# Cross-attention block followed by a routed mixture-of-experts feed-forward layer

A Trainium2 kernel in raw Bass, and a series of changes to it. Each change is traced through the code, then its result is given.

The kernel first runs attention over pairs of batch rows and then a gated feed-forward layer over experts, token chunks and weight halves. Each engine has its own instruction stream in the block: the sync engine issues the loads, Pool forms the low parts of context and weights and the normalisation terms, the scalar engine makes the high parts and activations, the vector engine handles statistics, residuals and other low parts, and the tensor engine multiplies. Operands are split into a high and a low `fp32r` part, and `three` lists three of the four products for `accumulate` to sum. Buffers such as `ctx_nat`, `mv2`, `rstd2`, `st_hi` and `hs` are reused from pair to pair or step to step, so counting semaphores order producers and consumers on different engines. The last pairs of attention are interleaved by hand with the first feed-forward steps.

## The inputs

The reference program's inputs, by name, type and shape:

~~~text
x: float32 [16, 112, 256]
ctx_1024: float32 [16, 375, 256]
L0_xattn_Wq: float32 [256, 256]
L0_xattn_bq: float32 [256]
L0_xattn_Wk: float32 [256, 256]
L0_xattn_bk: float32 [256]
L0_xattn_Wv: float32 [256, 256]
L0_xattn_bv: float32 [256]
L0_ffn_w_router: float32 [256, 8]
L0_ffn_w_gating: float32 [256, 8]
L0_ffn_w_gate: float32 [8, 256, 1024]
L0_ffn_w_up: float32 [8, 256, 1024]
L0_ffn_w_down: float32 [8, 1024, 256]
~~~

## The kernel

This version passes the check below. Parts that the changes do not touch are left out, as marked.

~~~python
import concourse.bass as bass
from concourse import mybir
from contextlib import ExitStack
def xattn_ffn_kernel(nc, x, ctx, wq, bq, wk, bk, wv, bv, w_router, w_gating, w_gate, w_up, w_down, out):
    fp32, fp32r = mybir.dt.float32, mybir.dt.float32r
    ALU, ACT, AX = mybir.AluOpType, mybir.ActivationFunctionType, mybir.AxisListType
    B, TQ, D = x.shape
    TK = ctx.shape[1]
    E, _, F = w_gate.shape
    P = 128
    DK = D // P
    KT = 3
    KP = TK // KT
    SK = TK + TK % 2
    PAIRS = B // 2
    TP = 2 * TQ
    T = B * TQ
    CH = 4
    TC = T // CH
    BC = B // CH
    HALVES = 2
    FH = F // HALVES
    FT = FH // P
    STEPS = HALVES * CH * FT
    LAG = 2
    HS = 4
    EARLY = 2 * FT
    SCALE = float(D) ** -0.5
    EPS = 1e-5
    TEMP = 0.1
    DMA = 16
    x_v = x.rearrange("b q d -> q b d")
    out_v = out.rearrange("b q d -> q b d")
    ctx_v = ctx.rearrange("(n two) (p t) d -> n p two (t d)", two=2, t=KT)
    gate_v = w_gate.rearrange("e (k p) (h f) -> e h p k f", p=P, h=HALVES)
    up_v = w_up.rearrange("e (k p) (h f) -> e h p k f", p=P, h=HALVES)
    down_v = w_down.rearrange("e (h t p) d -> e h p t d", p=P, h=HALVES)
    cw_dram = nc.dram_tensor("cw_dram", (E, T), fp32).ap()
    es = ExitStack()
    with es:
        def sb(name, shape, dt=fp32):
            return es.enter_context(nc.sbuf_tensor(name, shape, dt))
        def sem(name):
            return es.enter_context(nc.semaphore(name))
        def at_least(engine, semaphore, count):
            if not isinstance(count, int) or count > 0:
                engine.wait_ge(semaphore, count)
        ident = sb("ident", [P, P])
# ... lines 49 to 65 left out
        wr_hi = sb("wr_hi", [P, DK, 2 * E], fp32r)
        wr_lo = sb("wr_lo", [P, DK, 2 * E], fp32r)
        xs = sb("xs", [TQ, B, D])
        h_in_hi = sb("h_in_hi", [P, DK, T], fp32r)
        h_in_lo = sb("h_in_lo", [P, DK, T], fp32r)
        w_raw = sb("w_raw", [P, 3, DK * FH])
        w_hi = sb("w_hi", [P, HALVES, 3, DK * FH], fp32r)
        w_lo = sb("w_lo", [P, HALVES, 3, DK * FH], fp32r)
        cn_hi, cn_lo = [w[0:KP, HALVES - 1, :, :].rearrange("p a n -> p (a n)")[:, 0:4 * KT * D]
                        .rearrange("p (s b t d) -> p s b t d", s=2, b=2, t=KT) for w in (w_hi, w_lo)]
        ct_hi = sb("ct_hi", [P, 2, DK, SK], fp32r)
        ct_lo = sb("ct_lo", [P, 2, DK, SK], fp32r)
        shared = sb("shared", [P, 4 * KT * D])
        ctx_nat = shared[0:KP, :].rearrange("p (s b n) -> p s b n", s=2, b=2)
        xt_hi = sb("xt_hi", [P, DK, TP], fp32r)
        xt_lo = sb("xt_lo", [P, DK, TP], fp32r)
        q_hi = sb("q_hi", [P, DK, TP], fp32r)
        q_lo = sb("q_lo", [P, DK, TP], fp32r)
        at_hi = sb("at_hi", [P, DK, TP], fp32r)
        at_lo = sb("at_lo", [P, DK, TP], fp32r)
        pt_hi = sb("pt_hi", [KP, 2, KT, TQ], fp32r)
        pt_lo = sb("pt_lo", [KP, 2, KT, TQ], fp32r)
        st_hi = sb("st_hi", [P, DK, TP], fp32r)
        st_lo = sb("st_lo", [P, DK, TP], fp32r)
        bn1 = sb("bn1", [TQ, B, 6])
        mv1 = sb("mv1", [TQ, B, 2])
# ... lines 92 to 98 left out
        neg_top = sb("neg_top", [TQ, 2])
        mass = sb("mass", [TQ, 2])
        inv_mass = sb("inv_mass", [TQ, 2])
        logits = sb("logits", [TQ, B, 2 * E])
        lg = sb("lg", [TQ, B * 2, E])
        lg_f = lg[:, :, :].rearrange("p b e -> p (b e)")
        lg_top = sb("lg_top", [TQ, B * 2])
        lg_sum = sb("lg_sum", [TQ, B * 2])
        cw = sb("cw", [TQ, B, E])
        cw_sum = sb("cw_sum", [TQ, B])
        cw_t = sb("cw_t", [TQ, E, B])
        cw_rows = sb("cw_rows", [P, TQ])
        cw_all = shared[:, 0:T]
        acc = sb("acc", [P, DK, T])
        acc_f = acc[:, :, :].rearrange("p k t -> p (k t)")
        ctx_raw = acc_f[0:KP, 0:2 * KT * D].rearrange("p (b n) -> p b n", b=2)
        at0 = 2 * KT * D
        xn = acc_f[0:TQ, at0:at0 + 2 * D].rearrange("p (b n) -> p b n", b=2)
        at0 += 2 * D
        probs = acc_f[0:TQ, at0:at0 + 2 * TK].rearrange("p (b n) -> p b n", b=2)
        at0 += 2 * TK
        mix = acc_f[0:TQ, at0:at0 + 2 * D].rearrange("p (b n) -> p b n", b=2)
        part = sb("part", [P, 2, DK, TC])
        part_f = part[:, :, :, :].rearrange("p s k t -> p (s k t)")
        q_prod = part_f[0:TQ, 5 * D:7 * D].rearrange("p (b n) -> p b n", b=2)
# ... lines 124 to 133 left out
        ps = es.enter_context(nc.psum_tensor("ps", [P, 8, 512], fp32))
        ps_x = ps[:, 0, 0:DK * TP].rearrange("p (k t) -> p k t", k=DK)
        ps_c = ps[:, 1:3, 0:TK]
        ps_s = [ps[0:TQ, 3 + b, 0:SK] for b in range(2)]
        ps_p = [ps[0:KP, 5 + b, 0:KT * TQ].rearrange("p (t q) -> p t q", t=KT) for b in range(2)]
        ps_a = ps[0:TQ, 6, :].rearrange("p (b n) -> p b n", b=2)
        ps_at = ps[:, 6, 0:DK * TP].rearrange("p (k t) -> p k t", k=DK)
# ... lines 141 to 153 left out
        ps_y = [ps[0:TQ, 4 + 2 * i:6 + 2 * i, :] for i in range(2)]
        x_parts = [sem(f"x_part{i}") for i in range(4)]
        weights_in, biases_in, router_in = [sem("wq_in"), sem("wk_in")], sem("biases_in"), sem("router_in")
        wv_in, bv_in = sem("wv_in"), sem("bv_in")
# ... lines 158 to 185 left out
        def inside(p):
            return not isinstance(p, int) or 0 <= p < PAIRS
        def three(w_high, w_low, m_high, m_low):
            return [(w_high, m_high), (w_high, m_low), (w_low, m_high)]
        def accumulate(dst, passes, first=True, last=True):
            for i, (w, m) in enumerate(passes):
                ins = nc.tensor.matmul(dst, w, m, start=first and i == 0, stop=last and i == len(passes) - 1)
            return ins
        def low(dst, src, high):
            return nc.vector.tensor_tensor(dst, src, high.bitcast(fp32), ALU.subtract)
        def half_weights(parts, half):
            gate = parts[:, half, 0, :].rearrange("p (k f) -> p k f", k=DK)
            up = parts[:, half, 1, :].rearrange("p (k f) -> p k f", k=DK)
            down = parts[:, half, 2, :].rearrange("p (t d) -> p t d", t=FT)
            return gate, up, down
        pieces = [(i, slice(j * 512, (j + 1) * 512)) for i in range(3) for j in range(DK * FH // 512)]
        block = es.enter_context(nc.Block())
        @block.sync
        def _(sp):
            for i, src in enumerate((wq, wk)):
                sp.dma_start(wqk_raw[i], src.rearrange("(k p) n -> p k n", p=P)).then_inc(weights_in[i], DMA)
            sp.dma_start(xs[:, 0:2, :], x_v[:, 0:2, :]).then_inc(x_parts[0], DMA)
            with nc.allow_non_contiguous_dma("a few short rows"):
                for i, src in enumerate((bq, bk)):
                    sp.dma_start(b_raw[:, i, :], src.rearrange("(k p) -> p k", p=P)).then_inc(biases_in, DMA)
            sp.dma_start(ctx_raw, ctx_v[0]).then_inc(ctx_in, DMA)
            sp.dma_start(xs[:, 2:4, :], x_v[:, 2:4, :]).then_inc(x_parts[1], DMA)
            sp.dma_start(bv_all, bv[None, :].broadcast_to((TQ, D))).then_inc(bv_in, DMA)
            sp.dma_start(wv_raw, wv.rearrange("(k p) n -> p k n", p=P)).then_inc(wv_in, DMA)
            with nc.allow_non_contiguous_dma("a few short rows"):
                for i, src in enumerate((w_router, w_gating)):
                    sp.dma_start(wr_raw[:, :, i * E:(i + 1) * E], src.rearrange("(k p) n -> p k n", p=P)).then_inc(router_in, DMA)
            sp.dma_start(xs[:, 4:8, :], x_v[:, 4:8, :]).then_inc(x_parts[2], DMA)
            def load_ctx(p):
                sp.wait_ge(ct_ready, 2 * p)
                sp.dma_start(ctx_raw, ctx_v[p]).then_inc(ctx_in, DMA)
            def load_nat(p):
                at_least(sp, nat_in, DMA * p)
                at_least(sp, cn_lo_done, 2 * (p - 1))
                sp.dma_start(ctx_nat[:, bass.ds(p % 2, 1)], ctx_v[p].rearrange("p (s b) n -> p s b n", s=1)).then_inc(nat_in, DMA)
            def keep_input(p):
                sp.wait_ge(st_hi_done, p + 1)
                sp.wait_ge(st_lo_done, p + 1)
                sp.dma_start(h_in_hi[:, :, bass.ds(p * TP, TP)].bitcast(fp32), st_hi[:, :, :].bitcast(fp32)).then_inc(h_in_done, DMA)
                sp.dma_start(h_in_lo[:, :, bass.ds(p * TP, TP)].bitcast(fp32), st_lo[:, :, :].bitcast(fp32)).then_inc(h_in_done, DMA)
            def load_weights(e, half):
                at_least(sp, w_done, 2 * e + half)
                for i, v in enumerate((gate_v, up_v)):
                    sp.dma_start(w_raw[:, i, :].rearrange("p (k f) -> p k f", k=DK), v[e, half]).then_inc(w_in, DMA)
                sp.dma_start(w_raw[:, 2, :].rearrange("p (t d) -> p t d", t=FT), down_v[e, half]).then_inc(w_in, DMA)
            def load_cw(e, c):
                sp.dma_start(cw_all[:, c * TC:(c + 1) * TC],
                             cw_dram[e, c * TC:(c + 1) * TC][None, :].broadcast_to((P, TC))).then_inc(cw_in[c], DMA)
            load_nat(0)
            sp.dma_start(xs[:, 8:B, :], x_v[:, 8:B, :]).then_inc(x_parts[3], DMA)
            load_ctx(1)
            load_nat(1)
            load_weights(0, 0)
            load_ctx(2)
            load_nat(2)
            load_ctx(3)
            load_nat(3)
            with sp.Fori(2, PAIRS - 2) as p:
                load_ctx(p + 2)
                load_nat(p + 2)
                keep_input(p - 2)
            load_weights(0, 1)
            for p in range(PAIRS - 4, PAIRS):
                keep_input(p)
            sp.wait_ge(cw_rows_done, 1)
            sp.dma_start(cw_dram.rearrange("e (b t) -> (e b) t", t=TQ), cw_rows[:, :]).then_inc(cw_stored, DMA)
            sp.wait_ge(cw_stored, DMA)
            for c in range(CH):
                load_cw(0, c)
            with sp.Fori(0, E - 1) as e:
                load_weights(e + 1, 0)
                load_weights(e + 1, 1)
                for c in range(CH):
                    sp.wait_ge(part_done, 2 * CH * e + CH + c + 1)
# ... lines 265 to 268 left out
            sp.wait_ge(stored, DMA * CH)
        @block.gpsimd
        def _(pool):
            nc.gpsimd.memset(ident[:], 0.0).then_inc(zeros_set, 1)
            nc.gpsimd.memset(eps_c[:], EPS)
            nc.gpsimd.memset(power_c[:], -0.5)
            nc.gpsimd.memset(zero_c[:], 0.0)
            nc.gpsimd.memset(ones[:], 1.0)
            if SK > TK:
                for t in (ct_hi, ct_lo):
                    nc.gpsimd.memset(t[:, :, :, TK:SK].bitcast(fp32), 0.0)
            pool.wait_ge(zeros_set, 1)
            nc.gpsimd.affine_select(out=ident[:], in_=ident[:], compare_op=ALU.not_equal, fill=1.0, base=0,
                                    pattern=[[-1, P]], channel_multiplier=1).then_inc(consts_set, 1)
            pool.wait_ge(consts_set, 1)
            def norm_terms(mv, var, root, shift, bias, n, steps, done):
                nc.gpsimd.tensor_tensor(var, mv[:, :, 1], eps_c[:, 0:n], ALU.add).then_inc(norm_step, 1)
                pool.wait_ge(norm_step, steps + 1)
                nc.gpsimd.tensor_tensor(root, var, power_c[:, 0:n], ALU.pow).then_inc(norm_step, 1)
                pool.wait_ge(norm_step, steps + 2)
                nc.gpsimd.tensor_tensor(shift, mv[:, :, 0], root, ALU.mult).then_inc(norm_step, 1)
                pool.wait_ge(norm_step, steps + 3)
                nc.gpsimd.tensor_tensor(bias, zero_c[:, 0:n], shift, ALU.subtract).then_inc(done, 1)
            def norm2_terms(p, steps):
                pool.wait_ge(stats2_done, p + 1)
                norm_terms(mv2[:], var2[:], rstd2[:], shift2[:], bias2[:], 2, steps, bias2_done)
            def low_ctx(p):
                for b in range(2):
                    pool.wait_ge(cn_hi_done, 2 * p + b + 1)
                    nc.gpsimd.tensor_tensor(cn_lo[:, bass.ds(p % 2, 1), b, :, :], ctx_nat[:, bass.ds(p % 2, 1), b, :].rearrange("p s (t d) -> p s t d", t=KT),
                                            cn_hi[:, bass.ds(p % 2, 1), b, :, :].bitcast(fp32), ALU.subtract).then_inc(cn_lo_done, 1)
            def add_bv(p):
                pool.wait_ge(xn_done, p + 1)
                for b in range(2):
                    rows = xs[:, bass.ds(2 * p + b, 1), :]
                    ins = nc.gpsimd.tensor_tensor(rows, rows, bv_all[:, None, :], ALU.add)
                ins.then_inc(bv_added, 1)
            def low_weights(e, half, some=pieces):
                n = 2 * e + half
                pool.wait_ge(w_hi_done if some[-1] == pieces[-1] else w_hi_begun, n + 1)
                for i, s in some:
                    ins = nc.gpsimd.tensor_tensor(w_lo[:, half, i, s], w_raw[:, i, s], w_hi[:, half, i, s].bitcast(fp32), ALU.subtract)
                if some[-1] == pieces[-1]:
                    ins.then_inc(w_done, 1)
            def pair(p):
                if inside(p - 2):
                    norm2_terms(p - 2, 3 * (p + 2))
                if inside(p + 1):
                    add_bv(p + 1)
                if inside(p):
                    low_ctx(p)
            def norm1_terms(i, rows, stats):
                pool.wait_ge(stats1_done, stats)
                norm_terms(mv1[:, rows], var1[:, rows], rstd1[:, rows], shift1[:, rows], bias1[:, rows],
                           rows.stop - rows.start, 3 * i, bias1_done)
            norm1_terms(0, slice(0, 2), 1)
            norm1_terms(1, slice(2, 4), 2)
            norm1_terms(2, slice(4, 8), 4)
            pool.wait_ge(bv_in, DMA)
            add_bv(0)
            pair(0)
            low_weights(0, 0, pieces[:3])
            pair(1)
            norm1_terms(3, slice(8, B), 6)
            norm2_terms(0, 12)
            low_weights(0, 0, pieces[3:])
            add_bv(3)
            low_ctx(2)
            with pool.Fori(3, PAIRS - 2) as p:
                pair(p)
            for p in range(PAIRS - 2, PAIRS + 2):
                pair(p)
            def add_part(k, c):
                pool.wait_ge(part_done, k + 1)
                at_least(pool, acc_done, k - 2 * CH + 1)
                a = acc[:, :, c * TC:(c + 1) * TC]
                nc.gpsimd.tensor_tensor(a, a, part[:, c % 2, :, :], ALU.add).then_inc(acc_done, 1)
            def expert(e, first=False, last=False):
                if not first:
                    add_part(2 * CH * e - 1, CH - 1)
                low_weights(e, 1)
                if not first:
                    for c in range(CH):
                        add_part(2 * CH * e + c, c)
                if not last:
                    low_weights(e + 1, 0)
                for c in range(CH - 1):
                    add_part(2 * CH * e + CH + c, c)
# ... lines 357 to 361 left out
        def _(sc):
            def norm1(p):
                for b in range(2):
                    i = bass.ds(2 * p + b, 1)
                    ins = nc.scalar.activation(xn[:, b, :], xs[:, i, :], ACT.Identity, bias=bias1[:, i], scale=rstd1[:, i])
                ins.then_inc(xn_done, 1)
            def norm2(p):
                sc.wait_ge(bias2_done, p + 1)
                for b in range(2):
                    ins = nc.scalar.activation(xn2[:, b, :], xs[:, bass.ds(2 * p + b, 1), :], ACT.Identity,
                                               bias=bias2[:, b:b + 1], scale=rstd2[:, b:b + 1])
                ins.then_inc(xn2_done, 1)
            def xt_high(p):
                sc.wait_ge(xt_ready, p + 1)
                nc.scalar.copy(xt_hi[:], ps_x).then_inc(xt_hi_done, 1)
            def ct_high(p, b):
                sc.wait_ge(ct_ready, 2 * p + b + 1)
                nc.scalar.copy(ct_hi[:, b, :, 0:TK], ps_c).then_inc(ct_hi_done, 1)
            def q_high(p):
                sc.wait_ge(q_ready, p + 1)
                for j in range(DK):
                    ins = nc.scalar.activation(q_hi[:, j, :], ps_x[:, j, :], ACT.Identity, bias=qbias[:, j:j + 1])
                ins.then_inc(q_hi_done, 1)
            def exponentials(p):
                sc.wait_ge(neg_top_done, p + 1)
                for b in range(2):
                    nc.scalar.activation(probs[:, b, :], ps_s[b][:, 0:TK], ACT.Exp, bias=neg_top[:, b:b + 1],
                                         accum_out=mass[:, b:b + 1]).then_inc(probs_done, 1)
            def pt_high(p, b):
                sc.wait_ge(pt_ready, 2 * p + b + 1)
                nc.scalar.copy(pt_hi[:, b, :, :], ps_p[b]).then_inc(pt_hi_done, 1)
            def normalise(p):
                sc.wait_ge(mix_ready, p + 1)
                sc.wait_ge(mass_inverted, p + 1)
                for b in range(2):
                    ins = nc.scalar.activation(mix[:, b, :], ps_a[:, b, :], ACT.Identity, scale=inv_mass[:, b:b + 1])
                ins.then_inc(mix_done, 1)
            def at_high(p):
                sc.wait_ge(at_ready, p + 1)
                nc.scalar.copy(at_hi[:], ps_at).then_inc(at_hi_done, 1)
            def st_high(p):
                sc.wait_ge(x2t_ready, p + 1)
                at_least(sc, h_in_done, 2 * DMA * p)
                nc.scalar.copy(st_hi[:], ps_x2).then_inc(st_hi_done, 1)
            def cn_high(p):
                sc.wait_ge(nat_in, DMA * (p + 1))
                at_least(sc, mix_ready, p - 1)
                for b in range(2):
                    nc.scalar.copy(cn_hi[:, bass.ds(p % 2, 1), b, :, :],
                                   ctx_nat[:, bass.ds(p % 2, 1), b, :].rearrange("p s (t d) -> p s t d", t=KT)).then_inc(cn_hi_done, 1)
            def high_weights(e, half, some=pieces):
                n = 2 * e + half
                sc.wait_ge(w_in, 3 * DMA * (n + 1))
                at_least(sc, down_ready, CH * (n - 1))
                for i, s in some:
                    ins = nc.scalar.copy(w_hi[:, half, i, s], w_raw[:, i, s])
                ins.then_inc(w_hi_done if some[-1] == pieces[-1] else w_hi_begun, 1)
            def activate(e, s):
                n = STEPS * e + s
                sc.wait_ge(gate_ready, n + 1)
                at_least(sc, hid_done, n - 1)
                nc.scalar.activation(act[:, s % 2, :], ps_g[s % 2], ACT.Silu).then_inc(act_done, 1)
                sc.wait_ge(hid_done, n + 1)
                nc.scalar.copy(hs[:, 0, s % HS, :], hid[:, s % 2, :]).then_inc(hid_hi_done, 1)
# ... lines 426 to 438 left out
            norm1(1)
            ct_high(0, 1)
            sc.wait_ge(wv_in, DMA)
            nc.scalar.copy(wv_hi[:], wv_raw).then_inc(wv_hi_done, 1)
            sc.wait_ge(router_in, 2 * DMA)
            nc.scalar.copy(wr_hi[:], wr_raw[:]).then_inc(wv_hi_done, 1)
            def pair(p):
                if inside(p - 1):
                    pt_high(p - 1, 0)
                    pt_high(p - 1, 1)
                if inside(p + 1):
                    xt_high(p + 1)
                second = isinstance(p, int) and p == 1
                if inside(p) and not second:
                    cn_high(p)
                if inside(p + 1):
                    ct_high(p + 1, 0)
                if second:
                    cn_high(p)
                if inside(p - 2):
                    norm2(p - 2)
                if inside(p):
                    exponentials(p)
                if inside(p - 1):
                    normalise(p - 1)
                if inside(p + 1):
                    ct_high(p + 1, 1)
                if inside(p - 1):
                    at_high(p - 1)
                if inside(p - 1) and not inside(p - 2):
                    high_weights(0, 0, pieces[3:])
                if inside(p - 2):
                    st_high(p - 2)
                if not inside(p + 1):
                    activate(0, 0)
                if inside(p + 1):
                    q_high(p + 1)
                if not inside(p + 1):
                    activate(0, 1)
                if inside(p + 2):
                    sc.wait_ge(bias1_done, 4 if inside(p - 2) else 3)
                    sc.wait_ge(q_bk_done, p + 2)
                    norm1(p + 2)
            pair(0)
            high_weights(0, 0, pieces[:3])
            pair(1)
            with sc.Fori(2, PAIRS - 2) as p:
                pair(p)
            for p in range(PAIRS - 2, PAIRS):
                pair(p)
            last_pair = PAIRS - 1
            pt_high(last_pair, 0)
            pt_high(last_pair, 1)
            activate(0, 2)
            normalise(last_pair)
            at_high(last_pair)
            activate(0, 3)
            norm2(last_pair - 1)
            activate(0, 4)
            st_high(last_pair - 1)
            norm2(last_pair)
            st_high(last_pair)
            activate(0, 5)
            sc.wait_ge(cw_step, 2)
            lgv = lg[:, :, :].rearrange("p (b two) e -> p b two e", two=2)
            nc.scalar.activation(lgv[:, :, 0, :], lgv[:, :, 0, :], ACT.Exp)
            nc.scalar.activation(lgv[:, :, 1, :], lgv[:, :, 1, :], ACT.Exp, scale=1.0 / TEMP).then_inc(lg_exp, 1)
            activate(0, 6)
            activate(0, 7)
            def expert(e, first=False, last=False):
                for s in range(EARLY if first else 0, STEPS):
                    if s == (EARLY if first else LAG):
                        high_weights(e, 1)
                    if s == STEPS // 2 + LAG and not last:
                        high_weights(e + 1, 0)
                    activate(e, s)
# ... lines 515 to 519 left out
        def _(ve):
            def stats1(first, end):
                for b in range(first, end):
                    nc.vector.bn_stats(bn1[:, b, :], xs[:, b, :])
                nc.vector.drain()
                for b in range(first, end):
                    ins = nc.vector.bn_aggr(mv1[:, b, :], bn1[:, b, :])
                ins.then_inc(stats1_done, 1)
            def xt_low(p):
                ve.wait_ge(xt_hi_done, p + 1)
                low(xt_lo[:], ps_x, xt_hi[:]).then_inc(xt_lo_done, 1)
            def ct_low(p, b):
                ve.wait_ge(ct_hi_done, 2 * p + b + 1)
                low(ct_lo[:, b, :, 0:TK], ps_c, ct_hi[:, b, :, 0:TK]).then_inc(ct_lo_done, 1)
            def q_low(p):
                ve.wait_ge(q_hi_done, p + 1)
                for j in range(DK):
                    ins = nc.vector.scalar_tensor_tensor(q_lo[:, j, :], ps_x[:, j, :], qbias[:, j:j + 1],
                                                         q_hi[:, j, :].bitcast(fp32), ALU.add, ALU.subtract)
                ins.then_inc(q_lo_done, 1)
            def times_bk(p):
                nc.vector.drain()
                for b in range(2):
                    ins = nc.vector.tensor_tensor_reduce(q_prod[:, b, :], xn[:, b, :], v_row[:], 1.0, 0.0, ALU.mult, ALU.add,
                                                         accum_out=q_bk[:, b:b + 1])
                ins.then_inc(q_bk_done, 1)
# ... lines 546 to 555 left out
            def pt_low(p, b):
                ve.wait_ge(pt_hi_done, 2 * p + b + 1)
                low(pt_lo[:, b, :, :], ps_p[b], pt_hi[:, b, :, :]).then_inc(pt_lo_done, 1)
            def invert_mass(p):
                ve.wait_ge(probs_done, 2 * p + 2)
                nc.vector.reciprocal(inv_mass[:], mass[:]).then_inc(mass_inverted, 1)
            def at_low(p):
                ve.wait_ge(at_hi_done, p + 1)
                low(at_lo[:], ps_at, at_hi[:]).then_inc(at_lo_done, 1)
            def st_low(p):
                ve.wait_ge(st_hi_done, p + 1)
                low(st_lo[:], ps_x2, st_hi[:]).then_inc(st_lo_done, 1)
            def residual1(p):
                ve.wait_ge(o_ready, p + 1)
                ve.wait_ge(bv_added, p + 1)
                rows = xs[:, bass.ds(2 * p, 2), :]
                nc.vector.tensor_tensor(rows, rows, ps_o, ALU.add).then_inc(x1_done, 1)
            def stats2(p):
                nc.vector.drain()
                for b in range(2):
                    ins = nc.vector.bn_stats(bn2[:, b, :], xs[:, bass.ds(2 * p + b, 1), :])
                nc.vector.drain()
                for b in range(2):
                    ins = nc.vector.bn_aggr(mv2[:, b, :], bn2[:, b, :])
                ins.then_inc(stats2_done, 1)
            def keep_logits(p):
                ve.wait_ge(logits_ready, p + 1)
                nc.vector.tensor_copy(logits[:, bass.ds(2 * p, 2), :], ps_l).then_inc(logits_done, 1)
            def hidden(e, s):
                n = STEPS * e + s
                ve.wait_ge(act_done, n + 1)
                ve.wait_ge(up_ready, n + 1)
                at_least(ve, hid_hi_done, n - 1)
                nc.vector.tensor_tensor(hid[:, s % 2, :], act[:, s % 2, :], ps_u[s % 2], ALU.mult).then_inc(hid_done, 1)
                ve.wait_ge(hid_hi_done, n + 1)
                low(hs[:, 1, s % HS, :], hid[:, s % 2, :], hs[:, 0, s % HS, :]).then_inc(hid_lo_done, 1)
            nc.vector.memset(lg_f, 0.0).then_inc(lg_cleared, 1)
            ve.wait_ge(x_parts[0], DMA)
            stats1(0, 2)
            ve.wait_ge(biases_in, 2 * DMA)
            nc.vector.tensor_copy(b_split[:, :, :, 0], b_raw[:])
# ... lines 597 to 603 left out
            nc.vector.tensor_copy(bk_cols[:, :, :, :], b_split[:, 1, :, :, None].bitcast(fp32).broadcast_to((P, DK, 2, TQ))).then_inc(b_split_done, 1)
            ve.wait_ge(x_parts[1], DMA)
            stats1(2, 4)
            ve.wait_ge(m_hi_done, 1)
            nc.vector.scalar_tensor_tensor(m_lo[:], ps_m, SCALE, m_hi[:].bitcast(fp32), ALU.mult, ALU.subtract).then_inc(m_lo_done, 1)
# ... lines 609 to 616 left out
            times_bk(0)
            ve.wait_ge(x_parts[2], DMA)
            stats1(4, 6)
            q_low(0)
            stats1(6, 8)
            ct_low(0, 1)
            def pair(p):
                if inside(p - 1):
                    invert_mass(p - 1)
                    pt_low(p - 1, 0)
                    pt_low(p - 1, 1)
                if inside(p + 1):
                    xt_low(p + 1)
                if inside(p):
                    maxima(p)
                if inside(p + 1):
                    ct_low(p + 1, 0)
                    times_bk(p + 1)
                if inside(p - 1) and not inside(p - 2):
                    stats1(12, B)
                if inside(p - 1):
                    at_low(p - 1)
                if inside(p + 1):
                    ct_low(p + 1, 1)
                if inside(p - 2):
                    st_low(p - 2)
                if not inside(p + 1):
                    hidden(0, 0)
                if inside(p + 1):
                    q_low(p + 1)
                if not inside(p + 1):
                    hidden(0, 1)
                if inside(p - 1):
                    residual1(p - 1)
                if inside(p - 1) and inside(p + 1):
                    stats2(p - 1)
                if inside(p - 2):
                    keep_logits(p - 2)
            pair(0)
            ve.wait_ge(x_parts[3], DMA)
            stats1(8, 12)
            ve.wait_ge(wv_hi_done, 2)
            low(wv_lo[:], wv_raw, wv_hi[:]).then_inc(wv_lo_done, 1)
            low(wr_lo[:], wr_raw[:], wr_hi[:]).then_inc(wv_lo_done, 1)
            pair(1)
            with ve.Fori(2, PAIRS - 2) as p:
                pair(p)
            for p in range(PAIRS - 2, PAIRS):
                pair(p)
            last_pair = PAIRS - 1
            invert_mass(last_pair)
            pt_low(last_pair, 0)
            pt_low(last_pair, 1)
            hidden(0, 2)
            stats2(last_pair - 1)
            at_low(last_pair)
            hidden(0, 3)
            ve.wait_ge(xn2_done, last_pair)
            residual1(last_pair)
            stats2(last_pair)
            hidden(0, 4)
            st_low(last_pair - 1)
            keep_logits(last_pair - 1)
            st_low(last_pair)
            hidden(0, 5)
            keep_logits(last_pair)
            lv = logits[:, :, :].rearrange("p b (two e) -> p (b two) e", two=2)
            ve.wait_ge(logits_done, PAIRS)
            nc.vector.tensor_reduce(lg_top[:], lv, AX.X, ALU.max).then_inc(cw_step, 1)
            ve.wait_ge(cw_step, 1)
            nc.vector.tensor_tensor(lg[:], lv, lg_top[:, :, None].broadcast_to((TQ, 2 * B, E)), ALU.subtract).then_inc(cw_step, 1)
            ve.wait_ge(lg_exp, 1)
            nc.vector.tensor_reduce(lg_sum[:], lg[:], AX.X, ALU.add).then_inc(cw_step, 1)
            ve.wait_ge(cw_step, 3)
# ... lines 691 to 709 left out
            def expert(e, first=False, last=False):
                for s in range(EARLY if first else 0, STEPS + (LAG if last else 0)):
                    if s < STEPS:
                        hidden(e, s)
                    turn = 2 * FT if first and s == 2 * FT else s - 1 if s % FT == 1 and not (first and s in (1, FT + 1)) else None
                    if turn is not None:
                        i = 0 if s == 2 * FT else turn // FT - 1
                        k, c = 2 * CH * e + i, i % CH
                        ve.wait_ge(down_ready, k + 1)
                        ve.wait_ge(cw_in[c], DMA * ((e if i >= 0 else e - 1) + 1))
                        fresh = first and 0 <= i < CH
                        if not fresh:
                            at_least(ve, acc_done, k - 2 - CH + 1)
                        dst = acc[:, :, c * TC:(c + 1) * TC] if fresh else part[:, c % 2, :, :]
                        nc.vector.tensor_tensor(dst, ps_d[c % 2], cw_all[:, None, c * TC:(c + 1) * TC].broadcast_to((P, DK, TC)),
# ... lines 725 to 732 left out
            def residual2(c):
                ve.wait_ge(y_ready, c + 1)
                rows = xs[:, c * BC:(c + 1) * BC, :].rearrange("p (k b) d -> p k (b d)", k=DK)
                nc.vector.tensor_tensor(rows, rows, ps_y[c % 2], ALU.add).then_inc(y_done, 1)
# ... lines 737 to 742 left out
        def _(pe):
# ... lines 744 to 779 left out
            def mix_ctx(p):
                pe.wait_ge(pt_lo_done, 2 * p + 2)
                pe.wait_ge(cn_lo_done, 2 * p + 2)
                for b in range(2):
                    ins = accumulate(ps_a[:, b, :], [x for t in range(KT) for x in
                                                     three(pt_hi[:, b, t, :], pt_lo[:, b, t, :], cn_hi[:, p % 2, b, t, :], cn_lo[:, p % 2, b, t, :])])
                ins.then_inc(mix_ready, 1)
            def transpose_mix(p):
                pe.wait_ge(mix_done, p + 1)
                for b in range(2):
                    for k in range(DK):
                        ins = nc.tensor.transpose(ps_at[:, k, b * TQ:(b + 1) * TQ], mix[:, b, k * P:(k + 1) * P], ident[0:TQ, 0:TQ])
                ins.then_inc(at_ready, 1)
# ... lines 793 to 799 left out
            def transpose_norm2(p):
                pe.wait_ge(xn2_done, p + 1)
                at_least(pe, logits_done, p)
                for b in range(2):
                    for k in range(DK):
                        ins = nc.tensor.transpose(ps_x2[:, k, b * TQ:(b + 1) * TQ], xn2[:, b, k * P:(k + 1) * P], ident[0:TQ, 0:TQ])
                ins.then_inc(x2t_ready, 1)
            def route(p):
                pe.wait_ge(st_lo_done, p + 1)
                for b in range(2):
                    rows = slice(b * TQ, (b + 1) * TQ)
                    ins = accumulate(ps_l[:, b, :], [t for k in range(DK) for t in
                                                     three(st_hi[:, k, rows], st_lo[:, k, rows], wr_hi[:, k, :], wr_lo[:, k, :])])
                ins.then_inc(logits_ready, 1)
            def keep_busy(n):
                for _ in range(n):
                    nc.tensor.matmul(ps_idle, lg_f[:, 0:TQ], lg_f, start=True, stop=True)
# ... lines 817 to 844 left out
            def pair(p):
                if inside(p - 1):
                    transpose_probs(p - 1, 0)
                    transpose_probs(p - 1, 1)
                if not inside(p - 1):
                    scores(p, 0)
                if inside(p + 1):
                    transpose_norm(p + 1)
                if not inside(p - 1):
                    scores(p, 1)
                if inside(p - 1) and inside(p):
                    scores(p, 0)
                if inside(p + 1):
                    transpose_ctx(p + 1, 0)
                if inside(p - 1) and inside(p):
                    scores(p, 1)
                if inside(p - 1):
                    mix_ctx(p - 1)
                if not inside(p + 1):
                    gate_up(0, 0, first=True)
                if inside(p + 1):
                    transpose_ctx(p + 1, 1)
                if inside(p - 2):
                    transpose_norm2(p - 2)
                if inside(p - 1):
                    transpose_mix(p - 1)
                if inside(p + 1):
                    queries(p + 1)
                if not inside(p + 1):
                    pe.wait_ge(probs_done, 2 * PAIRS - 1)
                    gate_up(0, 1)
                if inside(p - 1):
                    if not inside(p - 2):
                        pe.wait_ge(wv_lo_done, 2)
                    values(p - 1)
                if inside(p - 2):
                    route(p - 2)
            def gate_up(e, s, first=False):
                n = STEPS * e + s
                half, c, f = s // (CH * FT), s // FT % CH, s % FT
                gate_hi, up_hi, _ = half_weights(w_hi, half)
                gate_lo, up_lo, _ = half_weights(w_lo, half)
                cols, toks = slice(f * P, (f + 1) * P), slice(c * TC, (c + 1) * TC)
                if s % (CH * FT) == 0:
                    pe.wait_ge(w_done, 2 * e + half + 1)
                if first and half == 0 and f == 0:
                    pe.wait_ge(h_in_done, 2 * DMA * PAIRS // CH * (c + 1))
                if first and s == EARLY:
                    pe.wait_ge(cw_rows_done, 1)
                at_least(pe, act_done, n - 1)
                accumulate(ps_g[s % 2], [t for k in range(DK) for t in
                                         three(gate_hi[:, k, cols], gate_lo[:, k, cols], h_in_hi[:, k, toks], h_in_lo[:, k, toks])]
                           ).then_inc(gate_ready, 1)
                at_least(pe, hid_done, n - 1)
                accumulate(ps_u[s % 2], [t for k in range(DK) for t in
                                         three(up_hi[:, k, cols], up_lo[:, k, cols], h_in_hi[:, k, toks], h_in_lo[:, k, toks])]
                           ).then_inc(up_ready, 1)
            def down(e, i, last=False):
                half, c, f, slot = i // (CH * FT) % HALVES, i // FT % CH, i % FT, i % HS
                _, _, down_hi = half_weights(w_hi, half)
                _, _, down_lo = half_weights(w_lo, half)
                pe.wait_ge(hid_lo_done, STEPS * e + i + 1)
                if f == 0:
                    at_least(pe, part_done, 2 * CH * e + i // FT - 1)
                    if last and half == HALVES - 1 and c >= 2:
                        pe.wait_ge(y_done, c - 1)
                for d in range(DK):
                    cols = slice(d * P, (d + 1) * P)
                    ins = accumulate(ps_d[c % 2][:, d, :],
                                     three(down_hi[:, f, cols], down_lo[:, f, cols], hs[:, 0, slot, :], hs[:, 1, slot, :]),
                                     first=f == 0, last=f == FT - 1)
                if f == FT - 1:
                    ins.then_inc(down_ready, 1)
# ... lines 918 to 924 left out
            def expert(e, first=False, last=False):
                for s in range(EARLY if first else 0, STEPS + (LAG if last else 0)):
                    if s < STEPS:
                        gate_up(e, s, first)
                    down(e, s - LAG, last)
                    if last and s >= STEPS // 2 + 2 * FT and s % FT == 0:
                        sum_rows((s - STEPS // 2) // FT - 2)
            pair(0)
            pair(1)
            with pe.Fori(2, PAIRS - 2) as p:
                pair(p)
            for p in range(PAIRS - 2, PAIRS):
                pair(p)
            last_pair = PAIRS - 1
            transpose_probs(last_pair, 0)
            gate_up(0, 2)
            transpose_probs(last_pair, 1)
            pe.wait_ge(probs_done, 2 * PAIRS)
            pe.wait_ge(pt_lo_done, 2 * PAIRS - 1)
            down(0, 0)
            mix_ctx(last_pair)
            down(0, 1)
            transpose_mix(last_pair)
            gate_up(0, 3)
            values(last_pair)
            gate_up(0, 4, first=True)
            transpose_norm2(last_pair - 1)
            down(0, 2)
            down(0, 3)
            route(last_pair - 1)
            transpose_norm2(last_pair)
            gate_up(0, 5)
            route(last_pair)
            gate_up(0, 6)
            gate_up(0, 7)
            pe.wait_ge(logits_done, PAIRS)
            down(0, 4)
            pe.wait_ge(cw_ready, 1)
            pe.wait_ge(act_done, EARLY - 1)
            nc.tensor.transpose(ps_cw, cw_t[:, :, :].rearrange("p e b -> p (e b)"), ident[0:TQ, 0:TQ]).then_inc(cw_rows_ready, 1)
            down(0, 5)
            expert(0, first=True)
# ... lines 967 to 970 left out
_INS = ['x', 'ctx_1024', 'L0_xattn_Wq', 'L0_xattn_bq', 'L0_xattn_Wk', 'L0_xattn_bk', 'L0_xattn_Wv', 'L0_xattn_bv',
        'L0_ffn_w_router', 'L0_ffn_w_gating', 'L0_ffn_w_gate', 'L0_ffn_w_up', 'L0_ffn_w_down']
def kernel(**inputs):
# ... lines 974 to 979 left out
    for name in _INS:
        a = _np.ascontiguousarray(inputs[name])
        arrays[f"in_{name}"] = a
        args.append(nc.dram_tensor(f"in_{name}", a.shape, _mybir.dt.from_np(a.dtype), kind="ExternalInput").ap())
    shape = tuple(inputs['x'].shape)
    args.append(nc.dram_tensor("out_dram", shape, _mybir.dt.from_np(_np.dtype('float32')), kind="ExternalOutput").ap())
# ... lines 986 to 988 left out
~~~

## The check

Each version is built for the chip and then run in the instruction-level simulator with its race detector on. The run must end, and the outputs must be finite and agree with the reference within bounds. A version can fail by a data race (a PSUM bank conflict among them), a semaphore race, a deadlock, NaN or inf, wrong values, a read of memory that it has not written, or a refusal by the build. The simulator fills memory that was never written with NaN and refuses most reads of bytes that still belong to an earlier tile.

## Change 1, to the kernel above

~~~diff
--- before.py
+++ after.py
@@ -75,8 +75,7 @@
                         .rearrange("p (s b t d) -> p s b t d", s=2, b=2, t=KT) for w in (w_hi, w_lo)]
         ct_hi = sb("ct_hi", [P, 2, DK, SK], fp32r)
         ct_lo = sb("ct_lo", [P, 2, DK, SK], fp32r)
-        shared = sb("shared", [P, 4 * KT * D])
-        ctx_nat = shared[0:KP, :].rearrange("p (s b n) -> p s b n", s=2, b=2)
+        ctx_nat = sb("ctx_nat", [KP, 2, KT * D])
         xt_hi = sb("xt_hi", [P, DK, TP], fp32r)
         xt_lo = sb("xt_lo", [P, DK, TP], fp32r)
         q_hi = sb("q_hi", [P, DK, TP], fp32r)
@@ -108,7 +107,7 @@
         cw_sum = sb("cw_sum", [TQ, B])
         cw_t = sb("cw_t", [TQ, E, B])
         cw_rows = sb("cw_rows", [P, TQ])
-        cw_all = shared[:, 0:T]
+        cw_all = sb("cw_all", [P, T])
         acc = sb("acc", [P, DK, T])
         acc_f = acc[:, :, :].rearrange("p k t -> p (k t)")
         ctx_raw = acc_f[0:KP, 0:2 * KT * D].rearrange("p (b n) -> p b n", b=2)
@@ -220,9 +219,8 @@
                 sp.wait_ge(ct_ready, 2 * p)
                 sp.dma_start(ctx_raw, ctx_v[p]).then_inc(ctx_in, DMA)
             def load_nat(p):
-                at_least(sp, nat_in, DMA * p)
-                at_least(sp, cn_lo_done, 2 * (p - 1))
-                sp.dma_start(ctx_nat[:, bass.ds(p % 2, 1)], ctx_v[p].rearrange("p (s b) n -> p s b n", s=1)).then_inc(nat_in, DMA)
+                sp.wait_ge(cn_lo_done, 2 * p)
+                sp.dma_start(ctx_nat[:], ctx_v[p]).then_inc(nat_in, DMA)
             def keep_input(p):
                 sp.wait_ge(st_hi_done, p + 1)
                 sp.wait_ge(st_lo_done, p + 1)
@@ -236,19 +234,19 @@
             def load_cw(e, c):
                 sp.dma_start(cw_all[:, c * TC:(c + 1) * TC],
                              cw_dram[e, c * TC:(c + 1) * TC][None, :].broadcast_to((P, TC))).then_inc(cw_in[c], DMA)
-            load_nat(0)
+            sp.dma_start(ctx_nat[:], ctx_v[0]).then_inc(nat_in, DMA)
             sp.dma_start(xs[:, 8:B, :], x_v[:, 8:B, :]).then_inc(x_parts[3], DMA)
             load_ctx(1)
-            load_nat(1)
             load_weights(0, 0)
             load_ctx(2)
+            load_nat(1)
+            load_ctx(3)
             load_nat(2)
-            load_ctx(3)
-            load_nat(3)
             with sp.Fori(2, PAIRS - 2) as p:
                 load_ctx(p + 2)
-                load_nat(p + 2)
+                load_nat(p + 1)
                 keep_input(p - 2)
+            load_nat(PAIRS - 1)
             load_weights(0, 1)
             for p in range(PAIRS - 4, PAIRS):
                 keep_input(p)
@@ -295,7 +293,7 @@
             def low_ctx(p):
                 for b in range(2):
                     pool.wait_ge(cn_hi_done, 2 * p + b + 1)
-                    nc.gpsimd.tensor_tensor(cn_lo[:, bass.ds(p % 2, 1), b, :, :], ctx_nat[:, bass.ds(p % 2, 1), b, :].rearrange("p s (t d) -> p s t d", t=KT),
+                    nc.gpsimd.tensor_tensor(cn_lo[:, bass.ds(p % 2, 1), b, :, :], ctx_nat[:, b, :].rearrange("p (s t d) -> p s t d", s=1, t=KT),
                                             cn_hi[:, bass.ds(p % 2, 1), b, :, :].bitcast(fp32), ALU.subtract).then_inc(cn_lo_done, 1)
             def add_bv(p):
                 pool.wait_ge(xn_done, p + 1)
@@ -408,7 +406,7 @@
                 at_least(sc, mix_ready, p - 1)
                 for b in range(2):
                     nc.scalar.copy(cn_hi[:, bass.ds(p % 2, 1), b, :, :],
-                                   ctx_nat[:, bass.ds(p % 2, 1), b, :].rearrange("p s (t d) -> p s t d", t=KT)).then_inc(cn_hi_done, 1)
+                                   ctx_nat[:, b, :].rearrange("p (s t d) -> p s t d", s=1, t=KT)).then_inc(cn_hi_done, 1)
             def high_weights(e, half, some=pieces):
                 n = 2 * e + half
                 sc.wait_ge(w_in, 3 * DMA * (n + 1))
~~~

The change gives ctx_nat a single-pair buffer, gives cw_all its own buffer, and issues each load_nat later in the sync queue. Two things are to be checked: whether waiting for cn_lo_done to reach 2 * p means that cn_high and low_ctx have finished reading ctx_nat, and whether the new order of load_ctx, load_nat and keep_input leaves no circular wait with cn_high.

`low_ctx` adds 1 to `cn_lo_done` per half, in pair order, so `2 * p` covers both halves of pairs 0 to p - 1. Each subtraction first waits for `cn_hi_done` at its own half, which the matching copy in `cn_high` raises. Load p therefore follows both readers of pair p - 1. `cn_high(p - 1)` had itself waited for `nat_in` at `DMA * p`, so only one load into `ctx_nat` is ever in flight.

Ahead of `load_nat(1)` stands `load_ctx(2)`, which needs `ct_ready` at 4, the count that `ct_high(1, 1)` awaits in the scalar `pair(0)`. `load_nat(1)` itself needs `cn_lo_done` at 2, from `low_ctx(0)` after `cn_high(0)`. Neither needs `cn_high(1)`, which sits in `pair(1)`.

In general `load_nat(p)` follows `load_ctx(p + 1)` (the last pair has none), needing `ct_ready` at 2p + 2, the count that `ct_high(p, 1)` awaits, and `low_ctx(p - 1)` after `cn_high(p - 1)`; both scalar calls are in `pair(p - 1)`. The nearest earlier `keep_input` is for pair p - 4, whose `st_high` is in `pair(p - 2)`. Each of these waits points backwards from `cn_high(p)`, so no circle forms.

Verdict: it passes the check.

Result: the version passed the check.

## Change 2, on top of change 1

~~~diff
--- before.py
+++ after.py
@@ -669,7 +669,7 @@
             stats2(last_pair - 1)
             at_low(last_pair)
             hidden(0, 3)
-            ve.wait_ge(xn2_done, last_pair)
+            ve.wait_ge(bias2_done, last_pair)
             residual1(last_pair)
             stats2(last_pair)
             hidden(0, 4)
~~~

The change makes the vector engine wait on bias2_done instead of xn2_done, at the same count, before residual1(last_pair). Two things are to be checked: whether the Pool engine has finished reading mv2 for the previous pair before stats2(last_pair) rewrites it, and whether norm2(last_pair - 1) has finished reading rstd2 and bias2 before norm2_terms rewrites them for last_pair.

In `norm_terms`, the first step reads `mv[:, :, 1]`, the third reads `mv[:, :, 0]`, and the fourth raises `done`, with a `norm_step` wait between steps. `bias2_done` at `last_pair` therefore means that Pool has read all of `mv2` for pair `last_pair - 1`. `stats2(last_pair)` may write `mv2`.

`norm2(last_pair - 1)` on the scalar engine waits for that same count, and only then reads `rstd2` and `bias2` in two activations. The increment that starts it also releases the vector engine into `residual1(last_pair)` and `stats2(last_pair)`. There `o_ready` comes from `values(last_pair)`, which the tensor engine issues before `transpose_norm2(last_pair - 1)`, its call that waits for `xn2_done` at `last_pair`. `hidden(0, 3)` vouches for the scalar engine no further than `activate(0, 3)`, which precedes `norm2(last_pair - 1)`.

`stats2(last_pair)` raises `stats2_done` to `last_pair + 1`. Apart from its own `norm_step`, that is all `norm2_terms(last_pair)` awaits before its `ALU.pow` step rewrites `rstd2`, while an activation of `norm2(last_pair - 1)` may still be reading it. `bias2` is exposed too, but is written two steps later. This is a data race on `rstd2`.

Verdict: it fails with a data race.

Result: the version failed with a data race.

~~~text
RaceCondition: Single-core race (core 0)
WRITE(rstd2) without proper synchronization with prior op READ(rstd2) which is Activation instruction #166, but this WRITE is only synchronized with Activation instructions through #165.
Prior Instruction I-869 : ACT Activation wait:S[bias2_done]>=7 out=[dt.float32@part_set:[[1792, 112], [1, 256]]] in=[dt.float32@xs_set+3072:[[4096, 112], [1, 256]], dt.float32@bias2_set:[[2, 112], [1, 1]], dt.float32@rstd2_set:[[2, 112], [1, 1]], 0] func=ActivationFunctionType.Identity 
Current Instruction I-430 :  PL TensorTensor wait:S[norm_step]>=34 out=[dt.float32@rstd2_set:[[2, 112], [1, 2]]] in=[dt.float32@var2_set:[[2, 112], [1, 2]], dt.float32@power_c_set:[[16, 112], [1, 2]]] op=AluOpType.pow  update:S[norm_step]++1
~~~

## Change 3, on top of change 1

~~~diff
--- before.py
+++ after.py
@@ -328,8 +328,8 @@
             low_weights(0, 0, pieces[:3])
             pair(1)
             norm1_terms(3, slice(8, B), 6)
+            low_weights(0, 0, pieces[3:])
             norm2_terms(0, 12)
-            low_weights(0, 0, pieces[3:])
             add_bv(3)
             low_ctx(2)
             with pool.Fori(3, PAIRS - 2) as p:
@@ -446,13 +446,10 @@
                     pt_high(p - 1, 1)
                 if inside(p + 1):
                     xt_high(p + 1)
-                second = isinstance(p, int) and p == 1
-                if inside(p) and not second:
+                if inside(p):
                     cn_high(p)
                 if inside(p + 1):
                     ct_high(p + 1, 0)
-                if second:
-                    cn_high(p)
                 if inside(p - 2):
                     norm2(p - 2)
                 if inside(p):
@@ -492,8 +489,8 @@
             at_high(last_pair)
             activate(0, 3)
             norm2(last_pair - 1)
+            st_high(last_pair - 1)
             activate(0, 4)
-            st_high(last_pair - 1)
             norm2(last_pair)
             st_high(last_pair)
             activate(0, 5)
@@ -630,7 +627,10 @@
                 if inside(p + 1):
                     ct_low(p + 1, 0)
                     times_bk(p + 1)
-                if inside(p - 1) and not inside(p - 2):
+                if not inside(p - 1):
+                    ve.wait_ge(x_parts[3], DMA)
+                    stats1(8, 12)
+                elif not inside(p - 2):
                     stats1(12, B)
                 if inside(p - 1):
                     at_low(p - 1)
@@ -651,8 +651,6 @@
                 if inside(p - 2):
                     keep_logits(p - 2)
             pair(0)
-            ve.wait_ge(x_parts[3], DMA)
-            stats1(8, 12)
             ve.wait_ge(wv_hi_done, 2)
             low(wv_lo[:], wv_raw, wv_hi[:]).then_inc(wv_lo_done, 1)
             low(wr_lo[:], wr_raw[:], wr_hi[:]).then_inc(wv_lo_done, 1)
@@ -669,11 +667,10 @@
             stats2(last_pair - 1)
             at_low(last_pair)
             hidden(0, 3)
-            ve.wait_ge(xn2_done, last_pair)
             residual1(last_pair)
+            st_low(last_pair - 1)
             stats2(last_pair)
             hidden(0, 4)
-            st_low(last_pair - 1)
             keep_logits(last_pair - 1)
             st_low(last_pair)
             hidden(0, 5)
@@ -948,8 +945,8 @@
             gate_up(0, 4, first=True)
             transpose_norm2(last_pair - 1)
             down(0, 2)
+            route(last_pair - 1)
             down(0, 3)
-            route(last_pair - 1)
             transpose_norm2(last_pair)
             gate_up(0, 5)
             route(last_pair)
~~~

The change reorders low_weights, cn_high(1), stats1(8, 12), st_high, st_low and route, and drops the xn2_done wait before residual1(last_pair). Two things are to be checked: whether cn_high(1) ahead of ct_high(2, 0) can always receive its nat_in count from load_nat(1), and whether st_low(last_pair - 1) can complete and places stats2(last_pair) after norm2(last_pair - 1) has read rstd2 and bias2.

`cn_high(1)` needs `nat_in` at 32. On `sp`, `load_nat(1)` follows `load_ctx(2)`, whose `ct_ready` count of 4 is the one `ct_high(1, 1)` awaits in the scalar `pair(0)`. `load_nat(1)` also needs `cn_lo_done` at 2, from `low_ctx(0)` after `cn_high(0)`. All of that precedes `pair(1)`, so nothing behind `cn_high(1)` feeds it, `ct_high(2, 0)` included.

`st_low(last_pair - 1)` waits for `st_hi_done` at `last_pair`. The scalar engine now issues `st_high(last_pair - 1)` directly after `norm2(last_pair - 1)`, ahead of `activate(0, 4)` and its `hid_done` wait for 5. It needs `x2t_ready` from `transpose_norm2(last_pair - 1)`, which the tensor engine issues before `route(last_pair - 1)`, so `st_low` completes and `route` gets its `st_lo_done`.

That transpose waited for `xn2_done` at `last_pair`: both activations had read `rstd2` and `bias2`, after `bias2_done` showed Pool finished with `mv2`. `stats2(last_pair)` follows `st_low` and inherits this order. `stats1(8, 12)` remains the fifth increment of `stats1_done`, and its `x_parts[3]` load is issued without a wait. On Pool, `low_weights(0, 0, pieces[3:])` waits for `w_hi_done` from the scalar `pair(1)`, which needs nothing from `norm2_terms(0)`: `norm2(0)` sits in `pair(2)`.

Verdict: it passes the check.

Result: the version passed the check.

## Change 4, on top of change 1

~~~diff
--- before.py
+++ after.py
@@ -669,7 +669,6 @@
             stats2(last_pair - 1)
             at_low(last_pair)
             hidden(0, 3)
-            ve.wait_ge(xn2_done, last_pair)
             residual1(last_pair)
             stats2(last_pair)
             hidden(0, 4)
~~~

The change removes the vector engine's wait on xn2_done before residual1(last_pair) and stats2(last_pair). Two things are to be checked: whether norm2(last_pair - 1) is ordered before the Pool engine rewrites rstd2 and bias2 for last_pair, and whether norm2_terms for last_pair - 1 has finished reading mv2 before stats2(last_pair) writes it.

`norm2_terms(last_pair)` rewrites `rstd2` and `bias2` once `stats2_done` reaches `last_pair + 1`, which `stats2(last_pair)` raises. `norm2(last_pair - 1)` reads both after `activate(0, 3)`. The vector engine's `hidden(0, 3)` proves the scalar engine no further than `activate(0, 3)`, and `o_ready` comes from `values(last_pair)`, issued before `transpose_norm2(last_pair - 1)` waits on `xn2_done`. This order is missing, but those writes start only after `stats2(last_pair)` has written `mv2`.

`stats2(last_pair - 1)` raises `stats2_done` to `last_pair`, and Pool then reads `mv2` in the first and third steps of `norm_terms`. The vector engine continues through `at_low`, `hidden(0, 3)` and `residual1(last_pair)`. The `bv_added` count there comes from `add_bv(last_pair)` in Pool's `pair(PAIRS - 2)`, whereas `norm2_terms(last_pair - 1)` runs in `pair(PAIRS)`. `st_low(last_pair - 1)`, tied through `st_high` and the transpose to `xn2_done`, stands after `stats2(last_pair)`. The drains cover the vector engine alone.

So `bn_aggr` for `last_pair` may overwrite `mv2` while Pool's first read for pair `last_pair - 1` is unfinished: a data race on `mv2`, met before the one on `rstd2`.

Verdict: it fails with a data race.

Result: the version failed with a data race.

~~~text
RaceCondition: Single-core race (core 0)
WRITE(mv2) without proper synchronization with prior op READ(mv2) which is Pool instruction #92, but this WRITE is only synchronized with Pool instructions through #91.
Prior Instruction I-420 :  PL TensorTensor wait:S[stats2_done]>=7 out=[dt.float32@var2_set:[[2, 112], [1, 2]]] in=[dt.float32@mv2_set+1:[[4, 112], [2, 2]], dt.float32@eps_c_set:[[16, 112], [1, 2]]] op=AluOpType.add  update:S[norm_step]++1
Current Instruction I-1819 : DVE BNStatsAggregate out=[dt.float32@mv2_set:[[4, 112], [1, 2]]] in=[dt.float32@bn2_set:[[12, 112], [1, 6]]] 
~~~

## Change 5, on top of change 1

~~~diff
--- before.py
+++ after.py
@@ -669,11 +669,10 @@
             stats2(last_pair - 1)
             at_low(last_pair)
             hidden(0, 3)
-            ve.wait_ge(xn2_done, last_pair)
             residual1(last_pair)
+            st_low(last_pair - 1)
             stats2(last_pair)
             hidden(0, 4)
-            st_low(last_pair - 1)
             keep_logits(last_pair - 1)
             st_low(last_pair)
             hidden(0, 5)
@@ -948,8 +947,8 @@
             gate_up(0, 4, first=True)
             transpose_norm2(last_pair - 1)
             down(0, 2)
+            route(last_pair - 1)
             down(0, 3)
-            route(last_pair - 1)
             transpose_norm2(last_pair)
             gate_up(0, 5)
             route(last_pair)
~~~

The change drops the xn2_done wait, moves st_low(last_pair - 1) ahead of stats2(last_pair) and hidden(0, 4), and moves route(last_pair - 1) ahead of down(0, 3). Two things are to be checked: whether stats2(last_pair) still follows the reads of rstd2 and bias2 in norm2(last_pair - 1), and whether the waits among st_low(last_pair - 1), st_high(last_pair - 1), activate(0, 4) and hidden(0, 4) form no cycle.

`st_low(last_pair - 1)` now precedes `stats2(last_pair)` and waits for `st_hi_done` at `last_pair`. `st_high(last_pair - 1)` supplies that after `x2t_ready`, and `transpose_norm2(last_pair - 1)` raises `x2t_ready` after `xn2_done` reached `last_pair`. Any `stats2(last_pair)` that starts would follow the reads of `rstd2` and `bias2`, so this place is ordered.

The scalar engine's order is unchanged: `norm2(last_pair - 1)`, `activate(0, 4)`, `st_high(last_pair - 1)`. With n = 4, `activate(0, 4)` gets its `gate_ready` of 5 from `gate_up(0, 4, first=True)`, runs the Silu, and then waits for `hid_done` at 5. The vector engine has finished `hidden(0, 0)` to `hidden(0, 3)`, so `hid_done` stands at 4. The fifth increment belongs to `hidden(0, 4)`, now queued behind `st_low(last_pair - 1)`.

`st_low` is parked with `st_hi_done` at `last_pair - 1`, one short, because `st_high(last_pair - 1)` is queued behind `activate(0, 4)`. Scalar waits for vector and vector for scalar. `route(last_pair - 1)` then parks the tensor engine on `st_lo_done`, and `keep_input(last_pair - 1)` parks `sp` on `st_hi_done`: a deadlock.

Verdict: it deadlocks.

Result: the version deadlocked.

~~~text
DeadlockException: Deadlock detected!
simulate(): machine quiescent with 54 timeline(s) still parked — deadlock:
  core 0 I-137: parked on SemWait { wait: SyncWait { sync_type: semaphore, id: 144, ant_name: Some("st_hi_done"), wait_mode: sem_ge_imm, wait_value: Some(7), wait_reg: None }, receive_overhead_ns: 0 }
  core 0 I-1816: parked on SemWait { wait: SyncWait { sync_type: semaphore, id: 144, ant_name: Some("st_hi_done"), wait_mode: sem_ge_imm, wait_value: Some(7), wait_reg: None }, receive_overhead_ns: 7 }
  core 0 I-1817: parked on DeviceAcquire { device: Engine { engine: DVE, component: WAIT_STAGE }, role: OTHER, parts: DeviceParts { mask: 65535, mode: 0 } }
  core 0 I-3388: parked on DeviceAcquire { device: Engine { engine: PE, component: WAIT_STAGE }, role: OTHER, parts: DeviceParts { mask: 65535, mode: 0 } }
[cut]
~~~
